# A change to a kernel

A Trainium2 kernel in raw Bass for eight cores. Each change is traced through the code before it is run; then its result is given, and at the end why.

## The inputs

From the reference program:

~~~python
kernel_name = 'mk_recurrent_d2_jaxref_r8_0ba7a1'
~~~

The reference program's inputs, by name, type and shape, before any split over the cores:

~~~text
L0_attn_x: float32 [4, 256, 512]
L0_attn_wq: float32 [512, 512]
L0_attn_wk: float32 [512, 512]
L0_attn_wv: float32 [512, 512]
L0_attn_wo: float32 [512, 512]
L0_ffn_gate_w: float32 [8, 512]
L0_ffn_gate_b: float32 [8]
L0_ffn_expert_w: float32 [8, 512, 512]
L0_ffn_expert_b: float32 [8, 512]
L1_attn_w_qkv: float32 [768, 512]
L1_attn_b_qkv: float32 [768]
L1_attn_w_dense: float32 [512, 512]
L1_attn_b_dense: float32 [512]
L1_ffn_router_w: float32 [4, 512]
L1_ffn_A: float32 [4, 16, 512]
L1_ffn_B: float32 [4, 512, 16]
~~~

## The kernel

This version passes the check below. Parts that the changes do not touch are left out, as marked.

~~~python
from collections import namedtuple
from contextlib import ExitStack
import numpy as np
import concourse.bass as bass
from concourse import mybir
from concourse.alu_op_type import AluOpType as ALU
F32 = mybir.dt.float32
F16 = mybir.dt.float16
BF16 = mybir.dt.bfloat16
U32 = mybir.dt.uint32
ACT = mybir.ActivationFunctionType
AX = mybir.AxisListType
CORES = 8
BATCH, SEQ, C = 4, 256, 512
P = 128
TILES = SEQ // P
CH = C // P
QT = (TILES, 1)
HEADS, HD = 32, 16
KV_HEADS = 8
GROUP = 4
PAIRS = GROUP // 2
GROUPS = HEADS // GROUP
BLK = 64
MAXROW = 3 * HD
# ... lines 26 to 29 left out
RANK, LORA = 16, 4
# ... lines 31 to 39 left out
LATE = W_QKV0 // 512
# ... lines 41 to 44 left out
SLOTS = 6
# ... lines 46 to 50 left out
def build(nc, a):
    ctx = ExitStack()
    with ctx:
# ... lines 54 to 63 left out
        w_b = sb("w_b", [P, 2, 512], F16)
# ... lines 65 to 72 left out
        ident16 = sb("ident16", [P, P], F16)
# ... lines 74 to 100 left out
        kT1 = w_all[:, LATE].rearrange("p a c (r n) -> p (a c) r n", r=2)
        qT1 = w_all[:, LATE + 1].rearrange("p a c (j n) -> p (a c) j n", j=PAIRS)[:, :, :, 0:P]
        qmT = sb("qmT", [P, PAIRS, SEQ], F16)
        p32 = sb("p32", [P, 4 * 512])
# ... lines 105 to 123 left out
        first = sb("first", [P, 1], mybir.dt.int32)
# ... lines 125 to 127 left out
        chosenT = sb("chosenT", [EXPERTS, SEQ], F16)
# ... lines 129 to 134 left out
        mid = sb("mid", [P, LORA * RANK])
        mid16 = sb("mid16", [P, 2, LORA * RANK], F16)
        midT = sb("midT", [P, P], F16)
# ... lines 138 to 140 left out
        psT = ps("psT", [P, 512])
        psO = ps("psO", [P, 512])
        tT = psT[:, :].bitcast(F16)
        o_ps = psO[:, 0:TILES * GROUP * (HD + 1)].rearrange("p (t h v) -> p t h v", t=TILES, h=GROUP)
        both = """x_in xn bn mv var rstd xt_ps xt_hi xt_lo proj small rope v_hi v_lo qk_hi qk_again qk_lo cleared logits top top_at top_f
            attn at_ps at_hi at_lo out th gated weighed"""
        one = """const x_32 x_out w_hi w_lo ones made masks rot cosx swap flags
# ... lines 148 to 154 stand in the diff
        pieces, until = [], {}
        def block_of(e):
            return (e + LATE) % EXPERTS
        def weight(name, dst, src, at, width):
            step = SLOT // width
            for c in range(0, CH, step):
                pieces.append((dst[:, :, c:c + step, at:at + width], src[c // step]))
            until[name] = len(pieces)
        def small_weight(name, dst, src):
            pieces.append((dst, src))
            until[name] = len(pieces)
        for part in range(3):
            weight(f"qkv0_{part}", w_all[:, part], a["w_qkv0"][part], 0, 512)
            if part == 0:
                small_weight("small", w_small[:], a["w_small"])
        for e in range(EXPERTS):
            weight(f"exp{e}", w_all[:, block_of(e)], a["w_exp"][e], 0, 512)
        weight("o0", w_o0, a["w_o0"], 0, C)
# ... lines 173 to 180 stand in the diff
            return i if i < SLOTS + EXTRA else (i - SLOTS - EXTRA) % SLOTS
        def piece_ahead(i):
            return i - SLOTS - EXTRA if i < 2 * SLOTS + EXTRA else i - SLOTS
        def slot_at(n):
            if n < SLOTS:
                return slots[:, n, :]
            half, n = (late[0], n - SLOTS) if n < SLOTS + 2 else (late[1], n - SLOTS - 2)
            return half[:, SLOT * n:SLOT * (n + 1)]
        def piece(i):
            dst, src = pieces[i]
# ... lines 191 to 195 left out
        def halves(n):
            return n - WHOLE
# ... lines 198 to 200 left out
        split_by = [until["exp0"] + k for k in range(2 * GROUPS + 2)]
        class Pieces:
            count = WHOLE
            def until(self, up_to):
# ... lines 205 to 212 left out
        def stacked(l, part, lo, hi):
            src = heads(rot, lo, hi)
            return src.unsqueeze(2).broadcast_to([P, KV_HEADS, 2, HD]) if l == 1 and part == 1 else src
# ... lines 216 to 222 left out
        def maxima_before(n):
            return 3 * min(n, GROUPS) + 2 * max(n - GROUPS, 0)
        def score_banks(l):
            return 3 if l == 0 else 2
        start_pe = [("turn", 0, 0), ("keep_warm", 2), ("queries0", 0), ("turn", 0, 1), ("queries0", 1), ("proj", 0, 1, 0), ("small", 0), ("proj", 0, 0, 1),
                    ("proj", 0, 1, 1), ("ranks",), ("proj", 0, 0, 2)]
        start_act = [("turn", 0, 0), ("turn", 0, 1), ("weights", 4), ("natural",), ("proj", 0, 0, 0), ("weights", 5), ("stack", 0, 0, 0), ("proj", 0, 1, 0), ("weights", 7),
                     ("stack", 0, 1, 0), ("proj", 0, 0, 1), ("stack", 0, 0, 1), ("proj", 0, 1, 1), ("stack", 0, 1, 1), ("proj", 0, 0, 2), ("weights", 8)]
        start_dve = [("turn", 0, 0), ("flags",), ("turn", 0, 1), ("weights", 4), ("proj", 0, 0, 0), ("natural",), ("weights", 5), ("again", 0, 0), ("proj", 0, 1, 0),
                     ("small", 0), ("choose", 0), ("weights", 6), ("proj", 0, 0, 1), ("weights", 7), ("again", 1, 0), ("proj", 0, 1, 1), ("ranks",),
                     ("again", 0, 1), ("again", 1, 1), ("proj", 0, 0, 2), ("weights", 8)]
# ... lines 234 to 246 stand in the diff
        def on_pe(x):
            return x[0] not in OFF_PE
        def out0_bank(t):
# ... lines 250 to 253 left out
        START_BANK = {("queries0", 0): 2, ("queries0", 1): 2, ("turn", 0, 0): 0, ("turn", 0, 1): 1, ("proj", 0, 0, 0): 2, ("proj", 0, 1, 0): 4, ("small", 0): 3, ("proj", 0, 0, 1): 5, ("proj", 0, 1, 1): 6,
                      ("ranks",): 2, ("proj", 0, 0, 2): 1, ("keep_warm", 2): 6}
        BETWEEN_BANK = {("turn", 1, 1): 5, ("keep_warm", 4): 0, ("proj", 1, 1, 0): 6, ("turn", 1, 0): 0, ("proj", 1, 1, 1): 1, ("proj", 1, 0, 1): 2, ("queries", 0): 5,
                        ("proj", 1, 1, 2): 6, ("keys", 0): 0, ("small", 1): 5, ("out0", 0): 2, ("out0", 1): 1, ("out0_rest", 0): 2, ("out0_rest", 1): 1,
                        ("y", 0): 4, ("y", 1): 3, ("gate", 0): 4, ("gate", 1): 3}
        def program(job, start, run0, between, run1):
            for x in start:
                job(START_BANK.get(x, 0), *x)
            run0(turns(0))
            for x in between:
                job(BETWEEN_BANK.get(x, 0), *x)
            run1(turns(1))
# ... lines 266 to 271 stand in the diff
        def turned_chunk(l):
            return psW[:, 0:P * TILES] if l == 0 else psT[:, K_AT // 2:K_AT // 2 + P * QT[l]]
        def queries(x, pair):
            return qT[x.group % 2][:, pair, :] if x.layer == 0 else qT1[:, x.group, pair, :]
        def keys(x, pair):
            return kT[x.group % 2][:, pair, :, :] if x.layer == 0 else kT1[:, x.group, :, :]
# ... lines 278 to 280 left out
        def exact_place(x):
            at, w = (0, 3 * 512) if x.layer == 0 else (2 * 512 * (x.group % 2), 2 * 512)
            return p32[:, at:at + w]
# ... lines 284 to 289 left out
        def low_place(x):
            if x.layer == 0 and x.group % 2 == 1:
                return w_o1[:].rearrange("p i c n -> p (i c n)")[:, 0:3 * 512]
# ... lines 293 to 299 stand in the diff
        def last_low(x):
            return max(x.n - 1, 0) if x.layer == 0 else max(GROUPS, x.n - 1)
        def last_in_place(x):
# ... lines 303 to 306 left out
        def _(sp):
            for t in range(TILES):
                sp.dma_start(x0[:, t, :], a["x"][:, t, :]).then_inc(s[f"x_in{t}"], 16)
            for i in range(N):
                if i == WHOLE:
                    sp.dma_start(const[:], a["const"]).then_inc(s["const"], 16)
                if i >= SLOTS + EXTRA:
                    if piece_ahead(i) < WHOLE:
                        sp.wait_ge(s["proj0"], TILES)
                    else:
                        sp.wait_ge(s["w_lo"], halves(piece_ahead(i) + 1))
# ... lines 318 to 322 left out
        def _(pool):
# ... lines 324 to 338 left out
            def clear(l):
                for t in range(TILES):
                    pool.memset(ks[l][:, t, :, MAXROW:FLAG], 1.0)
                    last = pool.memset(ks[l][:, t, :, FLAG + 1:BLK], 0.0)
                for t in range(QT[l]):
                    pool.memset(qs[l][:, t, :, MAXROW:FLAG], 0.0)
                    last = pool.memset(qs[l][:, t, :, FLAG + 1:BLK], 0.0)
                last.then_inc(s[f"cleared{l}"], 1)
            def clear_keys():
                pool.wait_ge(s["expert"], UNITS)
                pool.memset(w_all[:, LATE].rearrange("p a c n -> p (a c n)").bitcast(F32), 0.0).then_inc(s["off_diag"], 1)
            clear(0)
            pool.iota(iota, [[int(XS), SEQ]], base=0, channel_multiplier=0, allow_small_or_imprecise_dtypes=True)
# ... lines 352 to 358 left out
            def job(_, kind, *at):
                if kind == "var":
                    rms(1, *at)
                elif kind == "clear":
                    clear(*at)
                elif kind == "stack":
                    l, t, part = at
                    if l == 0:
                        m = number0(t, part)
                        lo, hi = 512 * m, 512 * (m + 1)
                    else:
                        m, lo, hi = PROJ1[t, part]
                    pool.wait_ge(s[f"qk_hi{l}"], m + 1)
                    dst, src, low = stacks(l, t, part), stacked(l, part, lo, hi), (2 if part == 1 else 1) * HD
# ... lines 373 to 379 stand in the diff
                    pool.wait_ge(s["chosen_T"], 1)
                pool.tensor_tensor(low_place(x)[:, 0:w], exact_place(x)[:, 0:w], high_place(x)[:, 0:w],
                                   ALU.subtract).then_inc(s["p_lo"], 1)
# ... lines 383 to 395 left out
        def _(act):
            so_far = Pieces()
            def split(up_to):
                for i in so_far.until(up_to):
                    act.wait_ge(*staged(i))
                    if i == until[f"exp{EXPERTS - 1}"]:
                        act.wait_ge(s["w_lo"], halves(SLOTS + EXTRA))
                    if i == until[f"exp{EXPERTS - LATE - 1}"]:
                        act.wait_ge(s["v_ps"], TILES)
                    dst, src = piece(i)
                    act.activation(dst[:, 0], src, ACT.Copy, scale=WS).then_inc(s["w_hi"], 1)
            def job(bank, kind, *at):
                ps = bank_of[bank]
                half = ps.bitcast(F16)
                if kind in ("weights", "high"):
                    split(*at)
                elif kind == "turn":
                    l, t = at
                    act.wait_ge(s[f"xt_ps{l}"], done(l, t))
                    if l == 0:
                        act.activation(x32T[:, :, t * P:(t + 1) * P], ps.rearrange("p (c n) -> p c n", c=CH),
                                       ACT.Copy, scale=XS * WS).then_inc(s["x_32"], 1)
                    act.activation(xT[:, 0, :, t * P:(t + 1) * P], ps.rearrange("p (c n) -> p c n", c=CH),
                                   ACT.Copy, scale=XS).then_inc(s[f"xt_hi{l}"], 1)
                elif kind == "proj":
                    l, t, part = at
                    if l == 0 and part < 2:
# ... lines 423 to 428 left out
                        act.activation(dst2[:, :, 1], src2[:, :, 0], ACT.Copy, scale=rope0[:, t, 2:3]).then_inc(s["rot"], 1)
                    elif l == 0:
                        act.wait_ge(s["v_ps"], t + 1)
                        act.activation(vs[0][:, t, :, 0:HD], heads(ps, 0, 512), ACT.Copy, scale=OUT).then_inc(s["v_hi0"], 1)
                    elif part == 1:
                        act.wait_ge(s["cosx"], PROJ1[t, part][0] + 1)
                        act.activation(vs[1][:, t, :, 0:HD], heads(ps, 128, 256), ACT.Copy, scale=OUT).then_inc(s["v_hi1"], 1)
                elif kind == "stack":
# ... lines 437 to 444 left out
                    act.activation(dst[..., 0:HD], stacked(l, part, lo, hi), ACT.Copy).then_inc(s[f"qk_hi{l}"], 1)
                    if l == 1:
                        j = 1 if part == 1 else 2
                        act.activation(dst[..., j * HD:(j + 1) * HD], stacked(l, part, lo, hi), ACT.Copy).then_inc(s["qk_again1"], 1)
                elif kind == "gather" and at[0] == 0:
                    act.wait_ge(s["gather"], 1)
                    for c in range(CH):
                        last = act.activation(xs[0][c][:], psBW[:, c // 2, SEQ * (c % 2):SEQ * (c % 2 + 1)], ACT.Copy)
                    last.then_inc(s["xs_hi"], 1)
                elif kind == "chosen":
                    act.wait_ge(s["chosen_T"], 1)
                    act.activation(permT[:], half[:, 0:TILES * SEQ].rearrange("p (t n) -> p t n", t=TILES), ACT.Copy, scale=XS * WS).then_inc(s["permT"], 1)
                    act.activation(chosenT[:], half[0:EXPERTS, TILES * SEQ:(TILES + 1) * SEQ], ACT.Copy, scale=XS).then_inc(s["chosenT"], 1)
                elif kind == "natural":
                    act.wait_ge(s["xn0"], TILES)
                    act.activation(x_nat[:, 0], xn[:], ACT.Copy, scale=XS).then_inc(s["nat_hi"], 1)
                elif kind == "split_y":
                    t, = at
                    act.wait_ge(s["mixed"], UNITS - 1 + t)
                    act.activation(y_split[:, 0, t, :], ffn[:, t, :], ACT.Copy, scale=OUT).then_inc(s["y_hi"], 1)
                elif kind == "choose" and at[0] == 1:
                    act.wait_ge(s["r_bias"], 1)
                    act.activation(r_exp[:], logits[1][:, 0, 0:LORA], ACT.Exp, bias=r_bias[:, 0:1]).then_inc(s["r_exp"], 1)
                elif kind == "gate":
                        t, = at
                        act.wait_ge(s["y_ps"], done(1, t))
                        act.activation(th[:, t, :], ps, ACT.Tanh, scale=0.5 * OUT).then_inc(s["th0"], 1)
                elif kind == "queries" and at[0] == 0:
                    act.wait_ge(s["queries1"], 1)
# ... lines 474 to 486 stand in the diff
            def turned(x):
                turned_queries_of(x)
                turned_keys_of(x)
            def turned_queries_of(x):
                act.wait_ge(s["t1"], x.n + 1)
                act.activation(qT[x.group % 2][:], turned_queries(x.layer), ACT.Copy).then_inc(s["q_t"], 1)
            def turned_keys_of(x):
                if x.n > 1:
                    act.wait_ge(s["st"], x.n - 1)
                dst, src = kT[x.group % 2], tT[:, K_AT:K_AT + PAIRS * SEQ].rearrange("p (j n) -> p j n", j=PAIRS)
                act.activation(dst[BLK:P, :, 1, :], src[BLK:P], ACT.Copy).then_inc(s["k_low"], 1)
            def with_maxima(x):
                act.wait_ge(s["t2"], x.n + 1)
                act.activation(qmT[:, :, 0:P * QT[x.layer]], turned_queries(x.layer), ACT.Copy).then_inc(s["qm_t"], 1)
            def softmax(x, part):
                n, w = x.n, score_banks(x.layer)
                scale = HD ** -0.5 if x.layer == 0 else 1.0 / HD
                src = scores_place(x).rearrange("p a n -> p (a n)")
                if part == 0:
# ... lines 506 to 508 left out
                    act.activation(high_place(x), src, ACT.Exp, scale=scale).then_inc(s["p_hi"], 1)
                else:
                    if n:
# ... lines 512 to 518 stand in the diff
                act.activation(aT[l][:, 0, c, :], turned_chunk(l), ACT.Copy, scale=XS).then_inc(s[f"at_hi{l}"], 1)
            def run0(these):
                turned(these[0])
                job(3, "gather", 0)
                turned(these[1])
                job(6, "proj", 0, 1, 2)
# ... lines 525 to 537 left out
                    split(split_by[2 * k + 3])
                split(until["kv1"])
                job(0, "split_y", 0)
                split(until["q1"])
# ... lines 542 to 548 stand in the diff
                        softmax(these[k - 1], 0)
                    if k < GROUPS:
                        with_maxima(these[k])
                    if k:
# ... lines 553 to 559 stand in the diff
            act.activation(r_bias[:], minus_half[:, 0:1], ACT.Exp)
            program(job, start_act, run0, between_act, run1)
        @block.vector
        def _(dve):
# ... lines 564 to 567 left out
            def split(up_to):
                for i in so_far.until(up_to):
                    dst, src = piece(i)
                    dve.wait_ge(s["w_hi"], halves(i + 1))
                    dve.scalar_tensor_tensor(out=dst[:, 1], in0=src, scalar=WS, in1=dst[:, 0],
                                             op0=ALU.mult, op1=ALU.subtract).then_inc(s["w_lo"], 1)
# ... lines 574 to 599 left out
            def choose():
# ... lines 601 to 606 left out
            def slots_of(ps):
# ... lines 608 to 614 left out
                with nc.allow_low_precision(reason="a whole number up to 8"):
                    dve.tensor_reduce(first[:], early[:], AX.X, ALU.add).then_inc(s["first"], 1)
# ... lines 617 to 628 left out
            def router_logits(ps):
                dve.wait_ge(s["small1"], 1)
                dve.tensor_scalar(logits[1][:, 0, 0:LORA], ps[:, 0:LORA], OUT, None, ALU.mult).then_inc(s["logits1"], 1)
                dve.tensor_copy(mid[:], ps[:, LORA:LORA + LORA * RANK]).then_inc(s["mid_raw"], 1)
# ... lines 633 to 640 left out
            def gates():
# ... lines 642 to 654 left out
                dve.tensor_tensor(each, each, r_gate[:].unsqueeze(2).broadcast_to([P, LORA, RANK]), ALU.mult).then_inc(s["mid"], 1)
                dve.wait_ge(s["mid"], 1)
                dve.tensor_copy(mid16[:, 0, :], mid[:]).then_inc(s["mid_hi"], 1)
                dve.wait_ge(s["mid_hi"], 1)
                dve.tensor_tensor(mid16[:, 1, :], mid[:], mid16[:, 0, :], ALU.subtract).then_inc(s["mid_lo"], 1)
# ... lines 660 to 669 left out
            def late_values(l, t, ps, lo, hi):
# ... lines 671 to 673 left out
            def job(bank, kind, *at):
# ... lines 675 to 720 left out
                elif kind == "proj":
# ... lines 722 to 728 left out
                    if l == 1:
                        n_h, half = KV_HEADS if part == 1 else HEADS // 2, HD // 2
# ... lines 731 to 761 left out
                elif kind == "gate":
# ... lines 763 to 779 left out
                elif kind == "queries" and at[0] == 1:
                    dve.wait_ge(s["queries1"], 2)
                    dve.tensor_copy(qT1[:, GROUPS // 2:GROUPS, :, :],
# ... lines 783 to 792 stand in the diff
                                             op0=ALU.add, op1=ALU.mult).then_inc(s["gated1"], 1)
                elif kind == "out1":
                    dve.wait_ge(s["gated1"], 1)
# ... lines 796 to 801 left out
            def k_turned(x):
# ... lines 803 to 805 left out
                dst, src = kT[x.group % 2], tT[:, K_AT:K_AT + PAIRS * SEQ].rearrange("p (j n) -> p j n", j=PAIRS)
                dve.tensor_copy(dst[0:BLK, :, 0, :], src[0:BLK]).then_inc(s["k_t"], 1)
            def maxima(x, lo=0, hi=3):
                at, first, q = maxima_before(x.n), GROUP * x.group, qs[x.layer]
                for j in range(lo, min(hi, score_banks(x.layer))):
                    dve.wait_ge(s["s_ps"], at + j + 1)
                    if x.layer == 0 and j == 0:
                        out, src = q[:, 0, first:first + GROUP, MAXROW], psS[:, at % 2, :].rearrange("p (h k) -> p h k", h=GROUP)
                    else:
                        pair = j - (x.layer == 0)
                        out = q[:, QT[x.layer] - 1, first + PAIRS * pair:first + PAIRS * (pair + 1), MAXROW]
                        src = psS[:, (at + j) % 2, :].rearrange("p (h k) -> p h k", h=PAIRS)
                    dve.tensor_reduce(out, src, AX.X, ALU.max, negate=True).then_inc(s["s_max"], 1)
            def outputs(x):
                l, g, n = x
                w = QT[l]
                if n:
                    dve.wait_ge(s[f"attn{(n - 1) // GROUPS}"], (n - 1) % GROUPS + 1)
                dve.wait_ge(s["pv"], n + 1)
                dve.reciprocal(recip[:, 0:w], o_ps[:, 0:w, :, HD]).then_inc(s["recip"], 1)
                dve.wait_ge(s["recip"], n + 1)
                if g % 2 == 0 and g:
                    dve.wait_ge(s[f"at_ps{l}"], g // 2)
                at = GROUP * HD * (g % 2)
                dst = attn[l][:, :, at:at + GROUP * HD].rearrange("p t (h d) -> p t h d", d=HD)
                dve.tensor_tensor(dst, o_ps[:, 0:w, :, 0:HD], recip[:, 0:w].unsqueeze(3).broadcast_to([P, w, GROUP, HD]),
                                  ALU.mult).then_inc(s[f"attn{l}"], 1)
            def low_rest(x):
                lo, hi = low_share(x), 512 * score_banks(x.layer)
                dve.wait_ge(s["p32"], x.n + 1)
                dve.wait_ge(s["pv"], last_low(x))
                dve.tensor_tensor(low_place(x)[:, lo:hi], exact_place(x)[:, lo:hi], high_place(x)[:, lo:hi],
                                  ALU.subtract).then_inc(s["p_lo_rest"], 1)
            def chunk_lo(x):
                l, c = x.layer, x.group // 2
                dve.wait_ge(s[f"at_hi{l}"], c + 1)
                dve.scalar_tensor_tensor(out=aT[l][:, 1, c, :], in0=turned_chunk(l), scalar=XS, in1=aT[l][:, 0, c, :],
                                         op0=ALU.mult, op1=ALU.subtract).then_inc(s[f"at_lo{l}"], 1)
# ... lines 844 to 846 left out
            def run0(these):
# ... lines 848 to 853 left out
                dve.wait_ge(s["first"], 1)
                loaded.append(dve.value_load(first[0:1, 0:1], min_val=1, max_val=EXPERTS))
                for k in range(GROUPS):
                    if k + 1 < GROUPS:
                        maxima(these[k + 1], 0, 2)
                    else:
                        chunk_lo(these[k - 2])
# ... lines 861 to 863 left out
                    if k > 2 and k % 2 == 1 and k + 1 < GROUPS:
                        chunk_lo(these[k - 2])
                    if k + 2 < GROUPS:
                        k_turned(these[k + 2])
                    if k == 0:
                        job(6, "proj", 0, 1, 2)
                    split(split_by[2 * k + 2 - (k == 0)])
                    if k + 1 == GROUPS:
                        split(until["kv1"])
                    job(0, "expert", k)
                    if k:
                        outputs(these[k - 1])
                low_rest(these[GROUPS - 1])
                job(0, "split_y", 0)
                job(7, "expert", EXPERTS)
                outputs(these[GROUPS - 1])
                job(0, "split_y", 1)
                chunk_lo(these[GROUPS - 1])
# ... lines 882 to 903 stand in the diff
                dve.memset(kT[i][BLK:P, :, 0, :], 0.0)
                dve.memset(kT[i][0:BLK, :, 1, :], 0.0)
            for l in range(2):
# ... lines 907 to 909 left out
            dve.tensor_copy(ident16[:], ident32)
# ... lines 911 to 921 left out
        def _(pe):
# ... lines 923 to 929 left out
            def product(out, lhs, t, w, lo, start=True, part=(0, STEPS)):
                at = slice(t * P, (t + 1) * P)
                steps = [(c, i, j) for c in range(CH) for i, j in ((0, 0), (0, 1), (1, 0))]
                for c, i, j in steps[slice(*part)]:
# ... lines 934 to 954 left out
            def turn_q(x):
                q, g, w = qs[x.layer], x.group, QT[x.layer]
                for j in range(PAIRS):
                    for t in range(w):
                        h = GROUP * g + 2 * j
                        at = (j * w + t) * P
                        last = pe.transpose(tT[:, at:at + P], q[:, t, h:h + 2, :].rearrange("p h k -> p (h k)"), ident16[:])
                return last
            def turn_qk(x):
# ... lines 964 to 969 left out
                if n > 1:
                    pe.wait_ge(s["qm_t"], n - 1)
                turn_q(x)
                for t in range(TILES):
                    for j in range(PAIRS):
                        at, h = K_AT + j * SEQ + t * P, GROUP * g + 2 * j
                        last = pe.transpose(tT[:, at:at + P], ks0[:, t, h:h + 2, :].rearrange("p h k -> p (h k)"), ident16[:])
                last.then_inc(s["t1"], 1)
            def scores(x, lo=0, hi=3):
                l, k, n = x
                used = maxima_before(n)
# ... lines 981 to 989 stand in the diff
                    if u > 1:
                        pe.wait_ge(s["s_max"], u - 1)
                    bank = psS[:, u % 2, :]
                    if l == 0 and i == 0:
                        pe.matmul(bank.rearrange("p (h k) -> p h k", h=GROUP), identb[:], mask_qk[:].unsqueeze(1).broadcast_to([P, GROUP, P]),
                                  start=True, stop=False, skip_group_check=True)
                        for j in range(PAIRS):
                            last = pe.matmul(bank[:, 2 * P * j:2 * P * (j + 1)].rearrange("p (h k) -> p h k", h=2), queries(x, j)[:, 0:P],
                                             keys(x, j)[:, :, 0:P], start=False, stop=True, skip_group_check=True)
                        last.then_inc(s["s_ps"], 1)
                    else:
                        j = i - (l == 0)
                        bank = bank.rearrange("p (h k) -> p h k", h=2)
                        pe.matmul(bank[:, :, P:SEQ], identb[:], mask_qk[:].unsqueeze(1).broadcast_to([P, 2, P]), start=True, stop=False,
                                  skip_group_check=True)
                        pe.matmul(bank, queries(x, j)[:, P * (QT[l] - 1):P * QT[l]], keys(x, j), start=False, stop=True,
                                  skip_group_check=True).then_inc(s["s_ps"], 1)
            def scores_t(x):
                l, k, n = x
                pe.wait_ge(s["qm_t"], n + 1)
                if n:
                    pe.wait_ge(s["p32"], last_in_place(x))
                place = scores_place(x)
                for bank in ((3, 4, 5) if l == 0 else ((3, 4), (5, 0))[k % 2]):
                    free(bank)
                if l == 0:
                    for j in range(PAIRS):
                        out = place[:, j, :].rearrange("p (h q) -> p h q", h=2)
                        pe.matmul(out[:, :, 0:P], identb[:], mask_kq[:].unsqueeze(1).broadcast_to([P, 2, P]), start=True, stop=False,
                                  skip_group_check=True)
                        for h in range(2):
                            pe.matmul(out[:, h, :], keys(x, j)[:, h, 0:P], qmT[:, j, :], start=False, stop=True, skip_group_check=True)
                else:
                    for j in range(PAIRS):
                        for h in range(2):
                            pe.matmul(place[:, 0, P * (2 * j + h):P * (2 * j + h + 1)], keys(x, j)[:, h, 0:P], qmT[:, j, 0:P],
                                      start=True, stop=True, skip_group_check=True)
                bank = place[:, 2 - l, :]
                at = P * (QT[l] - 1)
                pe.matmul(bank.rearrange("p (h q) -> p h q", h=GROUP), identb[:],
                          mask_kq[:].unsqueeze(1).broadcast_to([P, GROUP, P]), start=True, stop=False, skip_group_check=True)
                for j in range(PAIRS):
                    for h in range(2):
                        last = pe.matmul(bank[:, P * (2 * j + h):P * (2 * j + h + 1)], keys(x, j)[:, h, P:SEQ],
                                         qmT[:, j, at:at + P], start=False, stop=True, skip_group_check=True)
                last.then_inc(s["st"], 1)
            def values(x):
                l, g, n = x
                pe.wait_ge(s["p_lo"], n + 1)
                if low_share(x) < 512 * score_banks(l):
                    pe.wait_ge(s["p_lo_rest"], SHARED.index(n) + 1)
                if g == 0:
                    pe.wait_ge(s[f"v_lo{l}"], TILES)
                free(6)
                if n:
                    pe.wait_ge(s[f"attn{(n - 1) // GROUPS}"], (n - 1) % GROUPS + 1)
                for h in range(GROUP):
                    v = GROUP * g + h if l == 0 else g
                    for i in range(QT[l]):
                        t = i + TILES - QT[l]
                        for kt in range(t + 1):
                            if l == 0:
                                at = SEQ * h + P * t if kt == 0 else GROUP * SEQ + P * h
                            else:
                                at = 512 * kt + P * h
                            pe.matmul(o_ps[:, i, h, :], high_place(x)[:, at:at + P], vs[l][:, kt, v, 0:HD + 1], start=kt == 0, stop=False,
                                      skip_group_check=True)
                            pe.matmul(o_ps[:, i, h, 0:HD], high_place(x)[:, at:at + P], vs[l][:, kt, v, HD + 1:VW], start=False, stop=False,
                                      skip_group_check=True)
                            last = pe.matmul(o_ps[:, i, h, :], low_place(x)[:, at:at + P], vs[l][:, kt, v, 0:HD + 1], start=False,
                                             stop=kt == t, skip_group_check=True)
                last.then_inc(s["pv"], 1)
            def turn_chunk(x):
                l, g, _ = x
                if l == 0:
                    free(0)
                    held[0] = s["at_lo0"], g // 2 + 1
                elif g > 1:
                    pe.wait_ge(s[f"at_lo{l}"], g // 2)
                pe.wait_ge(s[f"attn{l}"], g + 1)
                for t in range(QT[l]):
                    last_ = pe.transpose(turned_chunk(l)[:, t * P:(t + 1) * P], attn[l][:, t, :], ident32)
                last_.then_inc(s[f"at_ps{l}"], 1)
            def taken(kind, *at):
                if kind == "turn":
                    return s[f"xt_lo{at[0]}"], done(*at)
                if kind == "small":
                    return (s["logits0"], TILES) if at[0] == 0 else (s["mid_raw"], 1)
                if kind == "proj":
                    l, t, part = at
                    if l == 1:
                        return (s["v_lo1"], done(1, t)) if part == 1 else (s["rope1"], PROJ1[t, part][0] + 1)
                    return (s["v_lo0"], t + 1) if part == 2 else (s["rope0"], number0(t, part) + 1)
# ... lines 1083 to 1089 stand in the diff
                    return s["gated0"], done(1, at[0])
                if kind == "queries0":
                    return s["rope0"], 1
                if kind == "ranks":
# ... lines 1094 to 1098 left out
                return s[{"chosen": "chosenT", "mid": "midT", "delta": "gated1", "out1": "weighed1"}[kind]], 1
            held = {}
            def free(bank):
                if bank in held:
                    pe.wait_ge(*held.pop(bank))
            def job(bank, kind, *at, lo=0, hi=STEPS):
# ... lines 1105 to 1107 left out
                half = ps.bitcast(F16)
                if lo == 0 and kind != "out0_rest" and (kind, *at) != ("queries0", 1):
                    free(bank)
                if hi == STEPS and kind not in ("out0", "keep_warm") and (kind, *at) != ("queries0", 0):
                    held[bank] = taken(kind, *at)
                if kind == "gather":
                    free((4, 0)[at[0]])
                    held[(4, 0)[at[0]]] = taken(kind, *at)
                if kind == "turn":
# ... lines 1117 to 1121 left out
                elif kind == "small":
                    l, = at
                    pe.wait_ge(s["w_lo"], halves(until["small"]))
# ... lines 1125 to 1128 left out
                    last_.then_inc(s[f"small{l}"], 1)
                elif kind == "proj":
                    l, t, part = at
                    if l == 0:
                        if part:
                            for at_lo, at_hi, late_ in ((0, STEPS // 2, 1), (STEPS // 2, STEPS, 0)):
                                if lo <= at_lo and at_hi <= hi:
                                    pe.wait_ge(s["w_lo"], halves(until[f"qkv0_{part}"] - late_))
# ... lines 1137 to 1143 left out
                    else:
                        w, row, b_at, w_at = (256, B_KV, 0, 512) if part == 1 else (256, B_Q, 128 * part, 128 * part)
                        pe.wait_ge(s["w_lo"], halves(until["kv1" if part == 1 else "q1"]))
# ... lines 1147 to 1190 left out
                elif kind == "expert":
                    u, = at
                    pe.wait_ge(s["w_lo"], halves(until[f"exp{min(u, EXPERTS - 1)}"]))
# ... lines 1194 to 1197 left out
                elif kind == "y":
                    t, = at
                    pe.wait_ge(s["w_lo"], halves(until["bias"]))
                    pe.wait_ge(s["chosenT"], 1)
                    pe.wait_ge(s["permT"], 1)
                    pe.wait_ge(s["p32"], GROUPS)
# ... lines 1204 to 1211 left out
                elif kind == "out0":
                    t, = at
                    pe.wait_ge(s["w_lo"], halves(until["o0"]))
                    pe.wait_ge(s["at_lo0"], CH - 1)
                    pe.wait_ge(s["s_max"], maxima_before(GROUPS))
# ... lines 1217 to 1223 left out
                elif kind == "queries":
# ... lines 1225 to 1228 left out
                    for j in range(HEADS // 4):
                        h = HEADS // 2 * hf + 2 * j
                        last_ = pe.transpose(half[:, j * P:(j + 1) * P], qs[1][:, 0, h:h + 2, :].rearrange("p h k -> p (h k)"), ident16[:])
                    last_.then_inc(s["queries1"], 1)
                elif kind == "keys":
# ... lines 1234 to 1236 left out
                    for h in range(KV_HEADS // 2):
                        for t in range(TILES):
                            last_ = pe.transpose(half[:, h * SEQ + t * P:h * SEQ + (t + 1) * P],
                                                 ks1[:, t, KV_HEADS // 2 * hf + h].rearrange("p r k -> p (r k)"), ident16[:])
# ... lines 1241 to 1250 stand in the diff
                        last_ = pe.matmul(ps, midT[0:(P, P // 2)[j], :], w_b[0:(P, P // 2)[j], j, :], start=j == 0, stop=j == 1)
                    last_.then_inc(s["delta"], 1)
                elif kind == "out1":
                    pe.wait_ge(s["w_lo"], halves(until["o1"]))
                    pe.wait_ge(s["at_lo1"], hi // 3)
# ... lines 1256 to 1259 left out
            def run0(these):
                job(6, "proj", 0, 1, 2, hi=STEPS // 2)
# ... lines 1262 to 1265 left out
                pe.wait_ge(s["first"], 1)
                loaded.append(pe.value_load(first[0:1, 0:1], min_val=1, max_val=EXPERTS))
# ... lines 1268 to 1270 left out
                job(6, "proj", 0, 1, 2, lo=STEPS // 2)
                for k in range(GROUPS):
                    pe.wait_ge(s["s_max"], maxima_before(k + 1))
# ... lines 1274 to 1276 left out
                    turn_q(these[k]).then_inc(s["t2"], 1)
# ... lines 1278 to 1281 left out
                    if k > 2 and k % 2 == 1:
                        turn_chunk(these[k - 2])
                    scores_t(these[k])
# ... lines 1285 to 1291 left out
                    if k:
                        values(these[k - 1])
                job(7, "expert", EXPERTS)
                values(these[GROUPS - 1])
                job(out0_bank(0), "out0", 0)
                turn_chunk(these[GROUPS - 1])
                job(y_bank(1), "y", 1)
# ... lines 1299 to 1335 stand in the diff
                add_row(bank_of[bank], B_O)
            def job_or_rest(bank, kind, *at):
                job(bank, kind, *at, lo=STEPS - 3 if kind == "out1" else 0)
            program(job_or_rest, start_pe, run0, between_pe, run1)
def kernel(**inputs):
# ... lines 1341 to 1343 left out
    rows = np.arange(W_QKV1).reshape(KV_HEADS, GROUP + 2, HD)
# ... lines 1345 to 1357 left out
    shared = {
        "w_small": chunks(np.concatenate([v["L0_ffn_gate_w"], v["L1_ffn_router_w"], v["L1_ffn_A"].reshape(-1, C)])),
        "w_qkv0": np.stack([whole(v["L0_attn_wq"]), whole(v["L0_attn_wk"]), whole(v["L0_attn_wv"])]),
        "bias": bias,
        "w_exp": np.stack([whole(w) for w in v["L0_ffn_expert_w"]]),
# ... lines 1363 to 1370 left out
    for core in range(CORES):
        b, half = divmod(core, TILES)
# ... lines 1373 to 1389 left out
~~~

## The check

Each version is built for the chip and then run in the instruction-level simulator with its race detector on. The run must end, and the outputs must be finite and agree with the reference within bounds. A version can fail by a data race, a semaphore race, a deadlock, NaN or inf, wrong values, a read of memory that it has not written, or a refusal by the build. The simulator fills memory that was never written with NaN and refuses most reads of bytes that still belong to an earlier tile.

## Change 1, to the kernel above

~~~diff
--- before.py
+++ after.py
@@ -148,7 +148,7 @@
             mid_raw chosen chosen_T chosenT permT ranks place slot_of early first perm upper nat_hi nat_lo gather xs_hi xs_lo sel twice apart mine ffn_in expert mixed y_hi y_lo y_ps resid
             t1 q_t k_t s_ps s_max t2 qm_t st p32 p_hi p_lo p_lo_rest pv recip ident k_low
             r_bias r_exp r_first r_sel r_eg r_sum r_rec r_gate mid mid_hi mid_lo mid_ps midT delta v_ps final
-            queries1 keys1 q_in k_in off_diag"""
+            queries1 keys1 q_in k_in k_first k_rest p32_first off_diag"""
         names = one.split() + [n + l for n in both.split() for l in "01"] + [f"staged{i}" for i in range(SLOTS + EXTRA)]
         s = {n: ctx.enter_context(nc.semaphore("s_" + n)) for n in names}
         block = ctx.enter_context(nc.Block())
@@ -173,8 +173,8 @@
         small_weight("bias", bias[:], a["bias"])
         weight("kv1", w_qkv1, a["w_kv1"], 512, 256)
         weight("q1", w_qkv1, a["w_q1"], 0, 512)
+        small_weight("b", w_b[:], a["w_b"])
         weight("o1", w_o1, a["w_o1"], 0, C)
-        small_weight("b", w_b[:], a["w_b"])
         N = len(pieces)
         late = [w_o0[:].rearrange("p a c n -> p (a c n)").bitcast(F32), w_qkv1[:].rearrange("p a c n -> p (a c n)").bitcast(F32)]
         def slot_no(i):
@@ -234,13 +234,14 @@
         start_pool = [("stack", 0, 0, 0), ("stack", 0, 1, 0), ("stack", 0, 0, 1), ("stack", 0, 1, 1)]
         between_pe = [("out0_rest", 1), ("y", 0), ("out0_rest", 0), ("turn", 1, 1), ("keep_warm", 4), ("proj", 1, 1, 0), ("proj", 1, 1, 1), ("turn", 1, 0),
                       ("proj", 1, 1, 2), ("proj", 1, 0, 1), ("queries", 0), ("keys", 0), ("small", 1)]
-        between_act = [("gate", 1), ("gate", 0), ("turn", 1, 1), ("high", until["o1"] - 1), ("stack", 1, 1, 0), ("turn", 1, 0), ("stack", 1, 1, 1), ("proj", 1, 1, 1),
-                       ("stack", 1, 1, 2), ("stack", 1, 0, 1), ("proj", 1, 0, 1), ("queries", 0), ("keys", 0), ("high", N)]
+        between_act = [("gate", 1), ("gate", 0), ("high", N), ("turn", 1, 1), ("stack", 1, 1, 0), ("turn", 1, 0), ("stack", 1, 1, 1), ("proj", 1, 1, 1),
+                       ("stack", 1, 1, 2), ("stack", 1, 0, 1), ("proj", 1, 0, 1), ("queries", 0), ("keys", 0)]
         between_dve = [("gate", 1), ("weigh", 1), ("resid", 1), ("var", 1), ("gate", 0), ("norm1", 1), ("weights", until["q1"]), ("turn", 1, 1), ("weigh", 0), ("resid", 0), ("var", 0),
-                       ("proj", 1, 1, 0), ("norm1", 0), ("proj", 1, 1, 1), ("turn", 1, 0), ("proj", 1, 1, 2), ("late_values", 1), ("proj", 1, 0, 1), ("late_values", 0), ("keys", 0), ("small", 1)]
+                       ("proj", 1, 1, 0), ("norm1", 0), ("proj", 1, 1, 1), ("turn", 1, 0), ("proj", 1, 1, 2), ("late_values", 1), ("proj", 1, 0, 1), ("weights", until["b"]), ("late_values", 0), ("keys", 0), ("small", 1)]
         between_pool = [("clear", 1), ("var", 1), ("var", 0), ("stack", 1, 1, 0), ("stack", 1, 1, 1), ("stack", 1, 1, 2), ("stack", 1, 0, 1)]
-        beside1 = {0: [(6, "keys", 1), (0, "queries", 1)], 2: [(0, "choose", 1)], GROUPS - 2: [(0, "gates"), (0, "weights", until["o1"])], GROUPS - 1: [(0, "weights", N)],
-                   GROUPS: [(3, "mid"), (1, "delta")]}
+        beside_pe = {0: [(6, "keys", 1), (0, "queries", 1)], 6: [(7, "mid")]}
+        beside_act = {0: [(6, "keys", 1)], 3: [(0, "choose", 1)], 6: [(7, "mid")], 8: [(1, "delta")]}
+        beside_dve = {0: [(6, "keys", 1), (0, "queries", 1)], 1: [(0, "weights", N - 1)], 2: [(0, "choose", 1)], 4: [(0, "gates")], 5: [(0, "weights", N)]}
         end = [(2, "out1"), (2, "add")]
         bank_of = [psW, psS[:, 0, :], psS[:, 1, :], psB[:, 0, :], psB[:, 1, :], psB[:, 2, :], psO[:], psT[:]]
         OFF_PE = ("gates", "add", "weights", "choose", "split_y", "late_values")
@@ -266,6 +267,7 @@
             for x in end:
                 job(*x)
         K_AT = PAIRS * SEQ
+        MID_AT = K_AT + 2 * P
         def turned_queries(l):
             w = P * QT[l]
             return tT[:, 0:PAIRS * w].rearrange("p (j n) -> p j n", j=PAIRS)
@@ -293,7 +295,7 @@
             if x.group % 2 == 0:
                 return p_lo[:, 0:512 * score_banks(x.layer)]
             return kT[0][:].rearrange("p j r n -> p (j r n)")
-        SHARED = (GROUPS - 1, TILES * GROUPS - 1)
+        SHARED = (GROUPS - 1, TILES * GROUPS - 2, TILES * GROUPS - 1)
         def low_share(x):
             w = 512 * score_banks(x.layer)
             return w if x.n not in SHARED else w // 2
@@ -373,7 +375,10 @@
                     pool.tensor_tensor(dst[..., low:low + HD], src, dst[..., 0:HD], ALU.subtract).then_inc(s[f"qk_lo{l}"], 1)
             def low_parts(x):
                 w = low_share(x)
-                pool.wait_ge(s["p32"], x.n + 1)
+                if x.n == SHARED[-1]:
+                    pool.wait_ge(s["p32_first"], 1)
+                else:
+                    pool.wait_ge(s["p32"], x.n + 1)
                 if last_low(x):
                     pool.wait_ge(s["pv"], last_low(x))
                 else:
@@ -474,13 +479,18 @@
                     act.activation(qT1[:, 0:GROUPS // 2, :, :], half.rearrange("p (g j n) -> p g j n", j=PAIRS, n=P),
                                    ACT.Copy).then_inc(s["q_in"], 1)
                 elif kind == "keys":
-                    at = slice(at[0] * KV_HEADS // 2, (at[0] + 1) * KV_HEADS // 2)
-                    act.wait_ge(s["keys1"], at.start // (KV_HEADS // 2) + 1)
+                    first = at[0] * KV_HEADS // 2
+                    act.wait_ge(s["keys1"], at[0] + 1)
                     act.wait_ge(s["off_diag"], 1)
-                    act.activation(kT1[BLK:P, at, 1, :], half.rearrange("p (h n) -> p h n", n=SEQ)[BLK:P], ACT.Copy).then_inc(s["k_in"], 1)
+                    src = half.rearrange("p (h n) -> p h n", n=SEQ)[BLK:P]
+                    if at[0] == 0:
+                        act.activation(kT1[BLK:P, 0:2, 1, :], src[:, 0:2], ACT.Copy).then_inc(s["k_first"], 1)
+                        act.activation(kT1[BLK:P, 2:4, 1, :], src[:, 2:4], ACT.Copy).then_inc(s["k_in"], 1)
+                    else:
+                        act.activation(kT1[BLK:P, first:first + KV_HEADS // 2, 1, :], src, ACT.Copy).then_inc(s["k_rest"], 1)
                 elif kind == "mid":
                     act.wait_ge(s["mid_ps"], 1)
-                    act.activation(midT[:], half[:, 0:P], ACT.Copy).then_inc(s["midT"], 1)
+                    act.activation(midT[:], half[:, MID_AT:MID_AT + P], ACT.Copy).then_inc(s["midT"], 1)
                 elif kind == "delta":
                     act.wait_ge(s["delta"], 1)
                     act.activation(th[:, 1, :], ps, ACT.Tanh, scale=0.5 * OUT).then_inc(s["th1"], 1)
@@ -512,7 +522,12 @@
                         act.wait_ge(s["p_lo"], last_in_place(x))
                     if last_in_place(x) > SHARED[0]:
                         act.wait_ge(s["p_lo_rest"], sum(m < last_in_place(x) for m in SHARED))
-                    act.activation(exact_place(x), src, ACT.Exp, scale=scale).then_inc(s["p32"], 1)
+                    if n == SHARED[-1]:
+                        w = low_share(x)
+                        act.activation(exact_place(x)[:, 0:w], src[:, 0:w], ACT.Exp, scale=scale).then_inc(s["p32_first"], 1)
+                        act.activation(exact_place(x)[:, w:], src[:, w:], ACT.Exp, scale=scale).then_inc(s["p32"], 1)
+                    else:
+                        act.activation(exact_place(x), src, ACT.Exp, scale=scale).then_inc(s["p32"], 1)
             def chunk_hi(x):
                 l, c = x.layer, x.group // 2
                 act.wait_ge(s[f"at_ps{l}"], c + 1)
@@ -542,7 +557,7 @@
                 job(0, "split_y", 1)
                 chunk_hi(these[GROUPS - 1])
             def run1(these):
-                for x in beside1[0]:
+                for x in beside_act[0]:
                     job(*x)
                 for k in range(GROUPS + 1):
                     if k:
@@ -553,7 +568,7 @@
                         softmax(these[k - 1], 1)
                     if k > 2 and chunked(these[k - 3]):
                         chunk_hi(these[k - 3])
-                    for x in beside1.get(k, []) if k else []:
+                    for x in beside_act.get(k, []) if k else []:
                         job(*x)
                 chunk_hi(these[GROUPS - 1])
             act.wait_ge(s["masks"], 1)
@@ -783,10 +798,14 @@
                                     ps.bitcast(F16).rearrange("p (g j n) -> p g j n", j=PAIRS, n=P)).then_inc(s["q_in"], 1)
                 elif kind == "keys":
                     half = ps.bitcast(F16).rearrange("p (h n) -> p h n", n=SEQ)
-                    at = slice(at[0] * KV_HEADS // 2, (at[0] + 1) * KV_HEADS // 2)
-                    dve.wait_ge(s["keys1"], at.start // (KV_HEADS // 2) + 1)
+                    first = at[0] * KV_HEADS // 2
+                    dve.wait_ge(s["keys1"], at[0] + 1)
                     dve.wait_ge(s["off_diag"], 1)
-                    dve.tensor_copy(kT1[0:BLK, at, 0, :], half[0:BLK]).then_inc(s["k_in"], 1)
+                    if at[0] == 0:
+                        dve.tensor_copy(kT1[0:BLK, 0:2, 0, :], half[0:BLK, 0:2]).then_inc(s["k_first"], 1)
+                        dve.tensor_copy(kT1[0:BLK, 2:4, 0, :], half[0:BLK, 2:4]).then_inc(s["k_in"], 1)
+                    else:
+                        dve.tensor_copy(kT1[0:BLK, first:first + KV_HEADS // 2, 0, :], half[0:BLK]).then_inc(s["k_rest"], 1)
                 elif kind == "delta":
                     dve.wait_ge(s["th1"], 1)
                     dve.scalar_tensor_tensor(out=th[:, 1, :], in0=th[:, 1, :], scalar=1.0, in1=ps,
@@ -882,22 +901,22 @@
                 split(until["q1"] - 1)
             def run1(these):
                 maxima(these[0])
-                for k in range(GROUPS + 1):
+                for k in range(GROUPS):
                     if k + 1 < GROUPS:
                         maxima(these[k + 1])
-                    if 1 < k < GROUPS:
-                        outputs(these[k - 2])
+                    else:
+                        low_rest(these[GROUPS - 2])
                     if k > 2 and chunked(these[k - 3]):
                         chunk_lo(these[k - 3])
-                    if k == GROUPS:
-                        low_rest(these[GROUPS - 1])
-                        outputs(these[GROUPS - 2])
-                    if k < GROUPS:
-                        for x in beside1.get(k, []):
-                            job(*x)
+                    if k > 1:
+                        outputs(these[k - 2])
+                    for x in beside_dve.get(k, []):
+                        job(*x)
+                outputs(these[GROUPS - 2])
+                low_rest(these[GROUPS - 1])
+                chunk_lo(these[GROUPS - 3])
                 outputs(these[GROUPS - 1])
-                for x in beside1[GROUPS]:
-                    job(*x)
+                job(1, "delta")
                 chunk_lo(these[GROUPS - 1])
             dve.memset(ones[:], XS).then_inc(s["ones"], 1)
             for i in range(2):
@@ -981,9 +1000,14 @@
                 if l == 0:
                     pe.wait_ge(s["k_t"], n + 1)
                     pe.wait_ge(s["k_low"], n + 1)
-                elif k % (GROUPS // 2) == 0:
-                    pe.wait_ge(s["q_in"], k // (GROUPS // 2) + 1)
-                    pe.wait_ge(s["k_in"], 2 * (k // (GROUPS // 2) + 1))
+                elif k == 0:
+                    pe.wait_ge(s["q_in"], 1)
+                    pe.wait_ge(s["k_first"], 2)
+                elif k == 2:
+                    pe.wait_ge(s["k_in"], 2)
+                elif k == GROUPS // 2:
+                    pe.wait_ge(s["q_in"], 2)
+                    pe.wait_ge(s["k_rest"], 2)
                 for i in range(lo, min(hi, score_banks(l))):
                     u = used + i
                     free(1 + u % 2)
@@ -1083,7 +1107,7 @@
                 if kind == "expert":
                     return s["mixed"], at[0] + 1
                 if kind in ("queries", "keys"):
-                    return (s["q_in"], at[0] + 1) if kind == "queries" else (s["k_in"], 2 * (at[0] + 1))
+                    return (s["q_in"], at[0] + 1) if kind == "queries" else (s[("k_in", "k_rest")[at[0]]], 2)
                 if kind == "out0_rest":
                     return s["weighed0"], done(1, at[0])
                 if kind == "y":
@@ -1241,10 +1265,9 @@
                     last_.then_inc(s["keys1"], 1)
                 elif kind == "mid":
                     pe.wait_ge(s["mid_lo"], 1)
-                    pe.wait_ge(s["p32"], TILES * GROUPS - 1)
-                    pe.transpose(half[:, 0:P], mid16[:].rearrange("p a n -> p (a n)"), ident16[:]).then_inc(s["mid_ps"], 1)
+                    pe.transpose(half[:, MID_AT:MID_AT + P], mid16[:].rearrange("p a n -> p (a n)"), ident16[:]).then_inc(s["mid_ps"], 1)
                 elif kind == "delta":
-                    pe.wait_ge(s["w_lo"], halves(N))
+                    pe.wait_ge(s["w_lo"], halves(until["b"]))
                     pe.wait_ge(s["s_max"], maxima_before(TILES * GROUPS))
                     pe.wait_ge(s["midT"], 1)
                     for j in range(2):
@@ -1299,37 +1322,34 @@
             def run1(these):
                 pe.wait_ge(s["at_lo0"], CH)
                 scores(these[0])
-                for x in beside1[0]:
+                for x in beside_pe[0]:
                     job(*x)
-                for k in range(GROUPS + 1):
+                for k in range(GROUPS):
+                    pe.wait_ge(s["s_max"], maxima_before(these[k].n + 1))
+                    pe.wait_ge(s["qm_t"], these[k].n)
+                    if k > 4:
+                        pe.wait_ge(s["at_lo1"], (k - 3) // 2)
+                    free(7)
+                    turn_q(these[k]).then_inc(s["t2"], 1)
                     if k + 1 < GROUPS:
                         scores(these[k + 1])
-                    if k < GROUPS:
-                        pe.wait_ge(s["s_max"], maxima_before(these[k].n + 1))
-                        pe.wait_ge(s["qm_t"], these[k].n)
-                        if k > 4:
-                            pe.wait_ge(s["at_lo1"], (k - 3) // 2)
-                        free(7)
-                        turn_q(these[k]).then_inc(s["t2"], 1)
-                        scores_t(these[k])
-                    if k < GROUPS and k > 1:
-                        values(these[k - 2])
-                    if 0 < k < GROUPS:
-                        for x in beside1.get(k, []):
-                            job(*x)
-                    if k == GROUPS:
+                    else:
+                        out1_bias(*end[0])
                         job(*end[0], lo=0, hi=3)
                     if k > 2 and chunked(these[k - 3]):
+                        pe.wait_ge(s["qm_t"], these[k].n + 1)
                         turn_chunk(these[k - 3])
-                    if k == GROUPS - 2:
-                        out1_bias(*end[0])
-                mid, delta = beside1[GROUPS]
-                job(*mid)
+                    for x in beside_pe.get(k, []) if k else []:
+                        job(*x)
+                    scores_t(these[k])
+                    if k > 1:
+                        values(these[k - 2])
                 job(*end[0], lo=3, hi=6)
                 values(these[GROUPS - 2])
+                turn_chunk(these[GROUPS - 3])
+                job(1, "delta")
                 job(*end[0], lo=6, hi=STEPS - 3)
                 values(these[GROUPS - 1])
-                job(*delta)
                 turn_chunk(these[GROUPS - 1])
             def out1_bias(bank, _):
                 pe.wait_ge(s["s_max"], maxima_before(TILES * GROUPS))
~~~

### Trace

1. Hunks in order.
 - Semaphores `k_first`, `k_rest`, `p32_first` are added.
 - Piece `b` moves before `o1`.
 - ACT's `("high", N)` moves to just after the gates. DVE gains `("weights", until["b"])`.
 - `beside1` splits into `beside_pe/act/dve`, and `mid` goes from bank 3 to bank 7 (psT).
 - `MID_AT = K_AT + 2 * P` is added.
 - `SHARED` becomes (7, 14, 15).
 - `low_parts` waits on `p32_first` for n=15, and `softmax` splits that activation.
 - `keys` is split over three semaphores on ACT and DVE. PE `scores` and `taken` follow it.
 - `mid` loses its `p32` wait. `delta` waits for `until["b"]`.
 - `run1` is reordered on ACT, DVE and PE.

2. Pieces. `late` cuts a half of 2048 fp32 in two, so SLOT=1024; a 512-wide weight is two pieces, kv1 is one, b is one. After q1 come b, o1a and o1b. The last load, N-1, reuses the slot of N-7 = until["q1"]-4, whose low half DVE has split in run0 (`split(until["q1"] - 1)`). ACT's early `("high", N)` therefore waits only on DMA and on work already done.

3. Does the earlier high split overwrite w_o1 while it still holds layer 0's odd-group low parts? The last reader is `values(these[GROUPS - 1])` in PE run0. ACT runs both gates first, each waiting on `y_ps`. Both y jobs follow those values on PE, and matmuls complete in program order. Closed by `act.wait_ge(s["y_ps"], done(1, t))`.

4. Keys. `k_first`, `k_in` and `k_rest` each get one increment from ACT and one from DVE, so each reaches 2. `scores` at k=0 and 1 needs groups 0–1 (`k_first`), k=2 needs 2–3 (`k_in`), k=4 needs 4–7 (`k_rest`). Bank 0 is freed on `k_in` ≥ 2, which comes after `k_first` on both engines. Bank 6 is freed on `k_rest` before `values` at k=2.

5. SHARED and n=15. Pool's half reads after `p32_first`; DVE's half reads after `p32` ≥ 16, set by the second activation. `values` for n=14 waits for `p_lo_rest` ≥ 2 and n=15 for ≥ 3; DVE issues rests 7, 14, 15 in that order. For 14, `low_rest` waits `pv` ≥ max(8,13)=13, which `values(these[4])` on PE k=6 gives. Counts agree.

6. Deadlock at the tail?
 - PE k=7: `turn_q(7)` needs maxima(7), done by DVE at k=6. out1 steps 0–3 need `at_lo1` ≥ 1 and `w_lo` for N, done by DVE k=5.
 - `values(5)` needs attn of group 4, from DVE k=6.
 - DVE `outputs(6)` needs `pv` 15 and `at_ps1` ≥ 3; PE gives them by `values(6)` and `turn_chunk(5)`, which needs attn ≥ 6 from DVE k=7.
 - `low_rest(15)`, `chunk_lo(5)`, then out1 steps 6–9 (`at_lo1` ≥ 3) and `values(7)` follow without a cycle. PE `delta` needs midT from ACT k=6.

 The router chain also runs forward: DVE choose at k=2, ACT choose at k=3, DVE gates at k=4, PE mid at k=6.

7. Bytes of `mid`. MID_AT is 512+256=768, so fp16 columns 768–895 of psT. Layer 1 `turned_queries` takes 0–255. `turned_chunk(1)` is fp32 256–383, which is fp16 512–767. Bytes are disjoint, but psT is 512 fp32, one 2 KiB bank. Nothing accumulates in it during layer 1.

8. Is the bank itself guarded around `mid`? In the loop the chunks are groups 1 (k=4) and 3 (k=6). This rests on `turn_chunk(these[GROUPS - 3])` being explicit at the tail, on `c = x.group // 2`, and on `at_lo1` ≥ (k-3)//2, which is 1 at k=5 and 2 at k=7; the body of `chunked` is left out. PE at k=6 does `turn_q(6)`, `scores(7)`, `wait_ge(qm_t, 15)`, `turn_chunk(these[3])`, then `(7, "mid")`.

9. `turn_chunk` for l=1 increments `at_ps1` to 2 and sets no `held` entry; only `if l == 0` does. So `free(7)` in the mid job finds nothing: `free(7)` at k=0 popped whatever earlier jobs had left. The mid branch is printed whole: `pe.wait_ge(s["mid_lo"], 1)` and the transpose. `mid_lo` comes from DVE's gates at k=4, two trips before DVE's `chunk_lo(these[3])`. Nothing in it covers chunk 1.

10. Against that transpose, ACT's `chunk_hi(these[3])` reads psT after `at_ps1` ≥ 2, and DVE's `chunk_lo` reads it after `at_hi1` ≥ 2. PE's write into psT is issued directly behind the transposes that release ACT. The next wait on these reads is `at_lo1` ≥ 2, at k=7, too late. Three lines of the PE `job` (1105–1107) are left out; the printed `free` call is what guards banks there.

11. A second pair stands beside it. ACT at k=6 runs `chunk_hi(3)`, then job `mid`, reading `half[:, MID_AT:MID_AT + P]` over all 128 partitions after `mid_ps`. DVE's `chunk_lo(3)`, released by `at_hi1`, reads the same bank over the same partitions. `mid_ps` and `at_hi1` do not order these two reads.

12. Does disjoint data excuse this? The Trainium skill's PSUM page says two engines on one bank and quadrant at once collide even at disjoint columns, reads against reads included. The kernel treats it so: `at_lo1` before `turn_q` guards disjoint columns only, and this change adds `qm_t` ≥ n+1 before `turn_chunk` for the same reason. Old `mid` used bank 3 behind a `p32` wait, now removed.

13. Weighing. Pieces, keys, shared low parts and the tail close. What remains is psT at k=6: PE's mid transpose against the ACT and DVE chunk reads, and ACT's mid read against DVE's `chunk_lo`, with no printed wait between them. Data bytes do not overlap, so values should be right if no bank rule is applied. The forecast is a data race by PSUM bank conflict. The doubt is whether the detector judges by order or by actual overlap in time.

Verdict before the run: it fails with a data race (chance of passing: 33 in 100).

### Result

The version failed with a data race.

~~~text
PsumBankConflict: PSUM bank conflict (core 0): Activation READ(psT) and the earlier PE WRITE(psT) both use PSUM bank 6, partitions 0-31, and nothing orders them: the earlier instruction is PE instruction #1128 and engine Activation is only synchronized with PE instructions through #1127.
Prior Instruction I-2829 :  PE Matmult wait:S[s_mid_lo]>=1 out=[dt.float16@psT_set+768:[[1024, 128], [1, 128]]] in=[dt.float16@ident16_set:[[128, 128], [1, 128]], dt.float16@mid16_set:[[128, 128], [1, 128]]] start_tensor_calc=True stop_tensor_calc=True is_transpose=True tile_size=(128, 128) tile_position=(0, 0)  update:S[s_mid_ps]++1
Current Instruction I-523 : ACT Activation wait:S[s_at_ps1]>=2 out=[dt.float16@aT1_set+128:[[1024, 128], [1, 128]]] in=[dt.float32@psT_set+256:[[512, 128], [1, 128]], 0, 16, 0] func=ActivationFunctionType.Copy  update:S[s_at_hi1]++1
~~~

## Trying a fix

Steps 9 and 10 found it: PE #1128 is the mid transpose at psT+768, waiting only on `s_mid_lo`. I-523 is `chunk_hi(these[3])`, released by `s_at_ps1>=2`, ordered through #1127. The transpose needs `at_lo1` ≥ 2, which also orders step 11's two reads.

~~~diff
--- before.py
+++ after.py
@@ -1266,4 +1266,5 @@
                 elif kind == "mid":
                     pe.wait_ge(s["mid_lo"], 1)
+                    pe.wait_ge(s["at_lo1"], 2)
                     pe.transpose(half[:, MID_AT:MID_AT + P], mid16[:].rearrange("p a n -> p (a n)"), ident16[:]).then_inc(s["mid_ps"], 1)
                 elif kind == "delta":
~~~

`at_lo1` reaches 2 only after ACT's and DVE's reads of chunk 3, so the write and ACT's later mid read follow both. No cycle appears: PE has already issued `scores(7)` and `turn_chunk(these[3])`, and DVE's `chunk_lo` precedes `outputs(these[4])`. `turn_q(7)` then frees bank 7 on `midT`. The remaining risk is a second fault in the reordered tail, which this stop at k=6 may have hidden. Chance of passing: 83 in 100.

The patched version passed the check.

The run confirms the forecast: no cycle and no second fault appeared; it did not run on a chip. The patch cures the fault, since the wait covers both chunk readers before PE writes, and `mid` keeps its new bank and trip. It gives up the overlap of those reads with the transpose and with `scores_t(these[6])` queued behind it. That `at_lo1` ≥ 2 means group 3's chunk rests on `chunked`, whose body is left out, so it is likely. What the try calls chunk 3 is that chunk, number 1 by `c = x.group // 2`; the message's `aT1_set+128` agrees with that number.

## Why change 1 failed

The deciding rule is the one in the message, and the Trainium skill's PSUM page agrees: two engines must not use one bank and quadrant at once, disjoint columns included. Before the change, `mid` was transposed into bank 3 after the loop, behind `pe.wait_ge(s["p32"], TILES * GROUPS - 1)`, so ACT's reads of that bank's scores were over.

A chip would be harmed whenever the two accesses overlap: the page gives a `PSUM_COLLISION` error, and colliding reads mostly return wrong data.

The trace in hindsight. The forecast was right. Steps 9 and 10 decided it, and both hold. Recounted: `MID_AT` is 512 + 256 = 768, the `qm_t` wait at k=6 is 15, and `at_lo1` is asked for 1 at k=6 and 2 at k=7. The message's bank 6 is physical; the code's index for psT is 7.

Step 13's doubt is settled: the detector judges by missing order. Step 8 rested on the unseen body of `chunked`, step 10 on unseen lines of `job`, step 2 on an inferred SLOT. Step 11's second pair was not reported; the patched version orders it, since `mid_ps` now comes after `at_lo1` has reached 2.

To carry over. When a PE write moves into a PSUM bank that ACT or DVE also use, list every ACT and DVE access to that bank, in the quadrants written, that may be open at the new place. For each, find the chain of waits that puts it before or after the write; disjoint columns do not excuse a missing one.
